# A change to a kernel

A Trainium2 kernel in Tile. Each change is traced through the code before it is run; then its result is given, and at the end why.

## The inputs

From the reference program:

~~~python
kernel_name = 'mk_gnn_ffn_d2_gnn_r8_2711c7'
~~~

The reference program's inputs, by name, type and shape:

~~~text
x: float32 [12500, 256]
src: int32 [212500]
dst: int32 [212500]
L0_gnn_W: float32 [256, 256]
L0_gnn_att_src: float32 [4, 64]
L0_gnn_att_dst: float32 [4, 64]
L0_gnn_bias: float32 [256]
L0_ffn_Wr: float32 [256, 8]
L0_ffn_br: float32 [8]
L0_ffn_W1: float32 [8, 256, 256]
L0_ffn_b1: float32 [8, 256]
L0_ffn_g1: float32 [8, 256]
L0_ffn_be1: float32 [8, 256]
L0_ffn_m1: float32 [8, 256]
L0_ffn_v1: float32 [8, 256]
L0_ffn_W2: float32 [8, 256, 256]
L0_ffn_b2: float32 [8, 256]
L0_ffn_g2: float32 [8, 256]
L0_ffn_be2: float32 [8, 256]
L0_ffn_m2: float32 [8, 256]
L0_ffn_v2: float32 [8, 256]
L0_ffn_Wo: float32 [8, 256, 256]
L0_ffn_bo: float32 [8, 256]
L1_gnn_W: float32 [256, 256]
L1_gnn_att_src: float32 [8, 32]
L1_gnn_att_dst: float32 [8, 32]
L1_gnn_bias: float32 [256]
L1_gnn_gamma: float32 [256]
L1_gnn_beta: float32 [256]
L1_ffn_W_gat: float32 [256, 16]
L1_ffn_att_src: float32 [4, 4]
L1_ffn_att_dst: float32 [4, 4]
L1_ffn_b_gat: float32 [16]
L1_ffn_ln_gamma: float32 [16]
L1_ffn_ln_beta: float32 [16]
L1_ffn_W1: float32 [4, 256, 512]
L1_ffn_b1: float32 [4, 512]
L1_ffn_W2: float32 [4, 512, 256]
L1_ffn_b2: float32 [4, 256]
L1_ffn_edge_index: int32 [2, 131072]
~~~

## The kernel

This version passes the check below. Parts that the changes do not touch are left out, as marked.

~~~python
from contextlib import ExitStack
import concourse.bass as bass
import concourse.tile as tile
from concourse import mybir
from concourse.bass import ds
F32 = mybir.dt.float32
F32R = mybir.dt.float32r
BF16 = mybir.dt.bfloat16
I32 = mybir.dt.int32
AF = mybir.ActivationFunctionType
ALU = mybir.AluOpType
AX = mybir.AxisListType
PSUM = bass.MemoryType.PSUM
DRAM = bass.MemoryType.DRAM
N = 12500
D = 256
P = 128
NT = 125
NTILE = N // NT
NPAIR = NTILE // 2
E0 = 212500
R0, C0 = 125, 1700
EG = 131072
RG, CG = 128, 1024
T0 = 18
TG = 17
NTG = 66
NTH = 104
FP = 64
BP = 2560
NEG = -1.0e30
PADV = 255.0
SB0, SBG = 100, 128
def window(ap, dims):
    return bass.AP(ap.tensor, ap.offset, dims, runtime_checks=ap.runtime_checks)
class Graph:
    def __init__(self, H, W, T, E, blk, nblk):
        self.H, self.W, self.T, self.E = H, W, T, E
        self.C = W // H
        self.ROW = W + 2 * H
        self.blk, self.nblk = blk, nblk
        self.eps_den = None
def build(tc, d, out, stop=None, force_slow=False):
    with ExitStack() as ctx:
        _build(ctx, tc, tc.nc, d, out, stop, force_slow)
def _build(ctx, tc, nc, d, out, stop, force_slow):
    v, s, pe, gp, sy = nc.vector, nc.scalar, nc.tensor, nc.gpsimd, nc.sync
    s.preload_act_table_set("natural_log_exp_and_others")
    cp = ctx.enter_context(tc.tile_pool(name="const", bufs=1))
    dr = ctx.enter_context(tc.tile_pool(name="dram", bufs=1, space=DRAM))
    g0 = Graph(4, D, T0, E0, SB0, E0 // SB0)
    g1 = Graph(8, D, T0, E0, SB0, E0 // SB0)
    g2 = Graph(4, 16, TG, EG, SBG, EG // SBG)
    g0.tab = dr.tile([N, g0.ROW], F32, name="tab0")
    g1.tab = dr.tile([N, g1.ROW], F32, name="tab1")
    g2.tab = dr.tile([N, g2.ROW], F32, name="tab2")
    g0.srcp = g1.srcp = dr.tile([E0 + BP], I32, name="srcp0")
    g0.dlp = g1.dlp = dr.tile([FP + E0 + BP], BF16, name="dlp0")
    g2.srcp = dr.tile([EG + BP], I32, name="srcp2")
    g2.dlp = dr.tile([FP + EG + BP], BF16, name="dlp2")
    dst2 = dr.tile([EG + P], I32, name="dst2")
    dst0p = dr.tile([E0 + P], I32, name="dst0p")
    g0.dsti = g1.dsti = dst0p
    g2.dsti = dst2
    x2d = dr.tile([N, D], F32, name="x2d")
    x3d = dr.tile([N, D], F32, name="x3d")
    xt3d = dr.tile([NPAIR + 1, P, 2 * 2 * NT], F32, name="xt3d")
    bmm = dr.tile([2, 4096], F32, name="bmm")
    scd = dr.tile([2, 2048], F32, name="scd")
    ident = cp.tile([P, P], F32, name="ident")
    anti = cp.tile([P, P], F32, name="anti")
    identb = cp.tile([P, P], BF16, name="identb")
    antib = cp.tile([P, P], BF16, name="antib")
    iorow_i = cp.tile([P, P], I32, name="iorow_i")
    iocol_i = cp.tile([P, 1], I32, name="iocol_i")
    gp.iota(iorow_i, pattern=[[1, P]], base=0, channel_multiplier=0)
    gp.iota(iocol_i, pattern=[[1, 1]], base=0, channel_multiplier=1)
    iorow = cp.tile([P, P], F32, name="iorow")
    iocol = cp.tile([P, 2], F32, name="iocol")
# ... lines 80 to 83 left out
    rcol = cp.tile([P, 1], F32, name="rcol")
# ... lines 85 to 88 left out
    ones = cp.tile([P, 1], F32, name="ones")
    v.memset(ones, 1.0)
    thr = cp.tile([P, 2], F32, name="thr")
    v.tensor_scalar(thr[:, 0:1], iocol[:, 0:1], float(NT), None, ALU.mult)
    v.tensor_scalar(thr[:, 1:2], iocol[:, 0:1], float(NT), float(NT), ALU.mult, ALU.add)
    zeros = cp.tile([P, T0], F32, name="zeros")
    v.memset(zeros, 0.0)
    flag0 = cp.tile([1, 1], I32, name="flag0")
    g0.rpi = g1.rpi = cp.tile([1, NTH], I32, name="rpi0")
    def bcast(pool, name, ap, n, rows=NT):
        t = pool.tile([rows, n], F32, name=name)
        sy.dma_start(t, ap.partition_broadcast(rows))
        return t
    def attw(pool, g, name, w, asrc, adst):
        H, W = g.H, g.W
        wc = pool.tile([P, 2, g.ROW], F32, name=f"wc{name}")
        sy.dma_start(wc[:, :, 0:W], w.rearrange("(k p) c -> p k c", p=P))
        with tc.tile_pool(name=f"attw{name}", bufs=1) as tp:
            ab = tp.tile([P, 2, W], F32, name="ab")
            sy.dma_start(ab[:, 0, :], asrc.rearrange("h c -> (h c)").partition_broadcast(P))
            sy.dma_start(ab[:, 1, :], adst.rearrange("h c -> (h c)").partition_broadcast(P))
            for k in range(2):
                for q in range(2):
                    pr = tp.tile([P, W], F32, name=f"pr{k}{q}")
# ... lines 113 to 117 left out
    def pads(g, pp):
        pi = pp.tile([P, BP // P], I32, name="pi")
        pb = pp.tile([P, FP], BF16, name="pb")
        v.memset(pi, 0)
        v.memset(pb, PADV)
        sy.dma_start(g.srcp[ds(g.E, BP)].rearrange("(p f) -> p f", p=P), pi)
        sy.dma_start(g.dlp[ds(FP + g.E, BP)].rearrange("(p f) -> p f", p=P), pb[:, : BP // P])
        sy.dma_start(g.dlp[0:FP].rearrange("(o f) -> o f", o=1), pb[0:1, :])
        return pi
    def local_numbers(g, pp, df, rows, cols):
        q = pp.tile([rows, cols], F32, name="q")
        big = 1.5 * 2.0**23
        v.tensor_scalar(q, df, 1.0 / (2 * NT), -0.498, ALU.mult, ALU.add)
        v.tensor_scalar(q, q, big, None, ALU.add)
        v.tensor_scalar(q, q, big, None, ALU.subtract)
        dl = pp.tile([rows, cols], BF16, name="dl")
        v.scalar_tensor_tensor(dl, q, -2.0 * NT, df, ALU.mult, ALU.add)
        sy.dma_start(g.dlp[ds(FP, g.E)].rearrange("(p f) -> p f", f=cols), dl)
    def row_starts(g, pp, pps, df, rows, cols, nt, name):
        cmp = pp.tile([rows, NTH], F32, name="cmp")
        thrr = pp.tile([P, NTH], F32, name="thrr")
        v.tensor_scalar(thrr, iorow[:, :NTH], float(NT), None, ALU.mult)
        v.tensor_scalar(cmp, thrr[:rows], df[:, cols - 1 : cols], None, ALU.is_gt)
        pr = pps.tile([P, 512], F32, name="mm")
        pe.matmul(pr[:NTH, 0:1], cmp, ones[:rows], start=True, stop=True)
        rf = pp.tile([NTH, 1], F32, name="rf")
        v.tensor_scalar(rf, pr[:NTH, 0:1], float(rows - 1), None, ALU.min)
        ri = pp.tile([NTH, 1], I32, name="ri")
        v.tensor_copy(ri, rf)
        rowi = pp.tile([NTH, cols], I32, name="rowi")
# ... lines 148 to 150 left out
        rowf = pp.tile([NTH, cols], F32, name="rowf")
        v.tensor_copy(rowf, rowi)
        cnt = pp.tile([NTH, 1], F32, name="cnt")
        v.tensor_scalar(rowf, rowf, thr[:NTH, 0:1], 0.0, ALU.is_lt, ALU.add, accum_out=cnt)
        rpc = pp.tile([NTH, 1], F32, name="rpc")
        v.scalar_tensor_tensor(rpc, rf, float(cols), cnt, ALU.mult, ALU.add)
        pr2 = pps.tile([P, 512], F32, name="mm")
        pe.matmul(pr2[0:1, :NTH], rpc, ident[:NTH, :NTH], start=True, stop=True)
        rpr = pp.tile([1, NTH], F32, name="rpr")
# ... lines 160 to 163 left out
        df1 = pp.tile([1, NTH], F32, name="df1")
        v.tensor_tensor(df1[:, :nt], rpr[:, 1 : nt + 1], rpr[:, 0:nt], ALU.subtract)
        ok = pp.tile([1, 4], F32, name="ok")
        mx = pp.tile([1, 2], F32, name="mx")
        v.tensor_reduce(mx[:, 0:1], df1[:, :nt], AX.X, ALU.max)
        v.tensor_scalar(ok[:, 0:1], mx[:, 0:1], win, None, ALU.is_le)
        df2 = pp.tile([1, NTH], F32, name="df2")
# ... lines 171 to 175 left out
    with tc.tile_pool(name="pre0", bufs=1) as pp, tc.tile_pool(name="pre0p", bufs=1, space=PSUM) as pps:
# ... lines 177 to 180 left out
        di = pp.tile([R0, C0], I32, name="di")
        sy.dma_start(di, d["dst"].rearrange("(p f) -> p f", f=C0))
        nx = pp.tile([R0, 1], I32, name="nx")
        v.memset(nx, N)
        sy.dma_start(nx[0 : R0 - 1], d["dst"].rearrange("(p f) -> p f", f=C0)[1:R0, 0:1])
        df = pp.tile([R0, C0 + 1], F32, name="df")
# ... lines 187 to 189 left out
        vio = pp.tile([R0, C0], F32, name="vio")
        viof = pp.tile([R0, 1], F32, name="viof")
        v.tensor_tensor(vio, df[:, 0:C0], df[:, 1 : C0 + 1], ALU.is_gt)
        v.tensor_reduce(viof, vio, AX.X, ALU.add)
        vps = pps.tile([1, 1], F32, name="vps")
# ... lines 195 to 197 left out
        okm = pp.tile([1, 1], F32, name="okm")
# ... lines 199 to 202 left out
    flag2 = cp.tile([1, 1], I32, name="flag2")
    g2.rpi = cp.tile([1, NTH], I32, name="rpi2")
    def sort_steps(pp, pps):
        ei = d["L1_ffn_edge_index"]
        esrc = pp.tile([P, CG], I32, name="esrc")
        edst = pp.tile([P, CG], I32, name="edst")
        sy.dma_start(esrc, ei[0].rearrange("(p f) -> p f", f=CG))
        sy.dma_start(edst, ei[1].rearrange("(p f) -> p f", f=CG))
        ka = pp.tile([P, CG], F32, name="ka")
        kb = pp.tile([P, CG], F32, name="kb")
# ... lines 213 to 215 left out
        sgn = pp.tile([P, 8], F32, name="sgn")
        bit = pp.tile([P, 1], I32, name="bit")
# ... lines 218 to 220 left out
        sgx = pp.tile([P, 8], F32, name="sgx")
        v.tensor_tensor(sgx[:, 0:6], sgn[:, 0:6], sgn[:, 1:7], ALU.mult)
        v.tensor_scalar(sgx[:, 7:8], sgn[:, 0:1], -1.0, None, ALU.mult)
        cur = [ka, kb]
        def negate(view, sc=-1.0):
            v.tensor_scalar(view, view, sc, None, ALU.mult)
        def stage(j):
            a, b = cur
            av = a.rearrange("p (n two w) -> p n two w", two=2, w=1 << j)
            bv = b.rearrange("p (n two w) -> p n two w", two=2, w=1 << j)
            v.tensor_tensor(bv[:, :, 0, :], av[:, :, 0, :], av[:, :, 1, :], ALU.min)
            v.tensor_tensor(bv[:, :, 1, :], av[:, :, 0, :], av[:, :, 1, :], ALU.max)
            cur.reverse()
        def turn():
            a, b = cur
            for hlf in range(2):
                pt = pps.tile([P, 512], F32, name="mm")
                for q in range(4):
                    c = (hlf * 4 + q) * P
                    pe.transpose(pt[:, q * P : (q + 1) * P], a[:, c : c + P], ident)
                s.copy(b[:, hlf * 512 : (hlf + 1) * 512], pt)
            cur.reverse()
# ... lines 243 to 274 left out
        df = pp.tile([RG, CG], F32, name="df")
# ... lines 276 to 281 left out
        okm = pp.tile([1, 1], F32, name="okm")
# ... lines 283 to 286 left out
    def rstd_of(sp, var, eps, name):
        sh = list(var.shape)
        vp = sp.tile(sh, F32, name=f"vp{name}")
        v.tensor_scalar(vp, var, eps, None, ALU.add)
        y = sp.tile(sh, F32, name=f"ry{name}")
        s.activation(y, vp, AF.Ln)
        s.activation(y, y, AF.Exp, scale=-0.5)
        t = sp.tile(sh, F32, name=f"rt{name}")
# ... lines 295 to 302 left out
    def layernorm(sp, xt, name):
        n = xt.shape[0]
        st = sp.tile([n, 6], F32, name=f"bst{name}")
        v.bn_stats(st, xt)
        mv = sp.tile([n, 2], F32, name=f"bmv{name}")
        v.bn_aggr(mv, st)
        y = rstd_of(sp, mv[:, 1:2], 1e-5, name)
        xn = sp.tile([n, D], F32, name=f"xn{name}")
        v.tensor_scalar(xn, xt, mv[:, 0:1], y, ALU.subtract, ALU.mult)
        return xn
    def turned(pm, xn):
        pt = pm.tile([P, 2, NT], F32, name="mm")
        for k in range(2):
            pe.transpose(pt[:, k, :], xn[:, k * P : (k + 1) * P], ident[:NT, :NT])
        return pt
    def table(sp, pm, g, wc, xT, i):
        pt = pm.tile([P, 512], F32, name="mm")
        for k in range(2):
            pe.matmul(pt[:NT, : g.ROW], xT[:, k, :], wc[:, k, :], start=(k == 0), stop=(k == 1))
        row = sp.tile([NT, g.ROW], F32, name="row", bufs=1)
        s.copy(row, pt[:NT, : g.ROW])
        sy.dma_start(g.tab[ds(i * NT, NT), :], row)
    def load_own(sp, g, i, bufs=None, name="own"):
        own = sp.tile([NT, g.ROW], F32, name=name, bufs=bufs)
        sy.dma_start(own, g.tab[ds(i * NT, NT), :])
        return own
    class Edges:
        def __init__(self, c, g, nt, ch, ring, wide, pu=2):
            self.g, self.nt, self.ch, self.wide = g, nt, ch, wide
            self.w = c.enter_context(tc.tile_pool(name="fw", bufs=2))
            self.r = c.enter_context(tc.tile_pool(name="fr", bufs=ring))
            self.po = c.enter_context(tc.tile_pool(name="fpo", bufs=1, space=PSUM))
            self.pc = c.enter_context(tc.tile_pool(name="fpc", bufs=1, space=PSUM))
            self.pu = c.enter_context(tc.tile_pool(name="fpu", bufs=pu, space=PSUM))
            self.ph = c.enter_context(tc.tile_pool(name="fph", bufs=1, space=PSUM))
            k = c.enter_context(tc.tile_pool(name="fk", bufs=1))
            H, T = g.H, g.T
            self.Q = [k.tile([P, 2, H, T], F32, name=f"Q{q}") for q in range(2)]
            self.z = [k.tile([P, 3 * H], F32, name=f"z{q}") for q in range(2)]
            self.fz = [k.tile([P, 3 * H], BF16, name=f"fz{q}") for q in range(2)]
            self.S = [k.tile([2 * H, P + 1], F32, name=f"S{q}") for q in range(2)]
            for q in range(2):
                v.memset(self.Q[q], NEG)
                v.memset(self.z[q], 0.0)
                v.memset(self.fz[q], 0.0)
                v.memset(self.S[q], NEG)
            self.cols = [(t, min(ch, T - t)) for t in range(0, T, ch)]
            self.chunks = [(i, q) for i in range(nt) for q in range(len(self.cols))]
            self.next = 0
            self.m = {}
            for _ in range(ring):
                self.gather()
        def gather(self):
            if self.next == len(self.chunks):
                return
            i, q = self.chunks[self.next]
            self.next += 1
            if q == 0:
                self.m[i] = self.pre(i)
            m, g = self.m[i], self.g
            H, T, W = g.H, g.T, g.W
            t0, n = self.cols[q]
            R = self.r.tile([P, self.ch, g.ROW], F32, name="R")
            for t in range(n):
                gp.indirect_dma_start(
                    out=R[:, t, :], out_offset=None, in_=g.tab[:, :],
                    in_offset=bass.IndirectOffsetOnAxis(ap=m["idx"][:, t0 + t : t0 + t + 1], axis=0))
            asc = m["asc"]
            s.copy(asc[:, 0, :, t0 : t0 + n], R[:, 0:n, W : W + H].rearrange("p t h -> p h t"))
            m["R"].append(R)
            if t0 + n == T:
                self.chain(m)
        def pre(self, i):
            g, w = self.g, self.w
            H, T, W, ROW = g.H, g.T, g.W, g.ROW
            par = i % 2
            m = dict(i=i, R=[])
            idx = w.tile([P, T + 1], I32, name="idx", bufs=3)
# ... lines 381 to 383 left out
            dlw = w.tile([P, T + 2], BF16, name="dlw")
            sy.dma_start(dlw, window(g.dlp[ds(st + (FP - 1), P * T + 2)], [[T, P], [1, T + 2]]))
            drow = w.tile([NT, P * T], BF16, name="drow")
# ... lines 387 to 389 left out
            prs = w.tile([NT, 3, 2 * H], BF16, name="prs")
            r1 = w.tile([NT, 2 * H], F32, name="r1")
# ... lines 392 to 397 left out
            aos = w.tile([P, 2, H, T], F32, name="aos")
            if self.wide:
                ao = self.po.tile([P, T, 3, 2 * H], F32, name="ao")
# ... lines 401 to 407 left out
            else:
                ao = self.po.tile([P, T, 2 * H], F32, name="ao")
# ... lines 410 to 413 left out
            nb = w.tile([P, T + 1], F32, name="nb")
            v.tensor_tensor(nb, dlw[:, 1 : T + 2], dlw[:, 0 : T + 1], ALU.not_equal)
            v.tensor_scalar(nb, nb, NEG, None, ALU.mult)
            nbm = w.tile([P, T], F32, name="nbm")
# ... lines 418 to 421 left out
            fm = w.tile([P, 2, T], F32, name="fm")
            v.tensor_tensor_scan(fm[:, 0, :], nb[:, 0:T], zeros[:, :T], 0.0, ALU.add, ALU.min)
            v.tensor_tensor_scan(fm[:, 1, :], nb[:, T:0:-1], zeros[:, :T], 0.0, ALU.add, ALU.min)
            ib = w.tile([P, 1], F32, name="ib")
# ... lines 426 to 430 left out
            pc = self.pc.tile([P, 2 * P + 2 * H], F32, name="pc")
            pe.matmul(pc[: 2 * H, 0:P], fz[:, 0 : 2 * H], identb, start=True, stop=False)
            pe.matmul(pc[: 2 * H, 0:P], fz[:, H : 3 * H], antib, start=False, stop=True)
            fs = w.tile([2 * H, P], BF16, name="fs")
            s.copy(fs, pc[: 2 * H, 0:P])
            es = w.tile([P, H, T], F32, name="es")
# ... lines 437 to 439 left out
            asc = w.tile([P, 2, H, T], F32, name="asc")
            m.update(idx=idx, own=own, oht=oht, aos=aos, fm=fm, fs=fs, pc=pc, es=es, asc=asc)
            return m
        def chain(self, m):
            g, w = self.g, self.w
            H, T, W, ROW = g.H, g.T, g.W, g.ROW
# ... lines 446 to 449 left out
            sc = w.tile([P, 2, H, T], F32, name="sc")
# ... lines 451 to 457 left out
            srv = w.tile([2 * H, P], F32, name="srv")
# ... lines 459 to 462 left out
            e2 = w.tile([P, 2, H, T], F32, name="e2")
# ... lines 464 to 467 left out
            seg = w.tile([P, H, T], F32, name="seg")
# ... lines 469 to 479 left out
        def sums(self, i):
            if i >= self.nt:
                return None, load_own(self.w, self.g, i, 2, "own_alone")
            g, w, m = self.g, self.w, self.m.pop(i)
            H, T, W, C = g.H, g.T, g.W, g.C
            ohs = []
            for t0, n in self.cols:
                po = self.ph.tile([P, 8, P], BF16, name="po")
                for t in range(n):
                    pe.transpose(po[:, t, :NT], m["oht"][:, :, t0 + t], identb[:NT, :NT])
                oh = w.tile([P, self.ch, NT], F32, name="oh", bufs=len(self.cols))
                s.copy(oh[:, 0:n, :], po[:, 0:n, :NT])
                ohs.append(oh)
            U = self.pu.tile([P, g.ROW], F32, name="U")
# ... lines 494 to 499 left out
            return U[:NT], m["own"]
    class SlowPools:
        def __init__(self, c):
            self.w = c.enter_context(tc.tile_pool(name="sw", bufs=1))
            self.p = c.enter_context(tc.tile_pool(name="sp", bufs=1, space=PSUM))
            k = c.enter_context(tc.tile_pool(name="sk", bufs=1))
            self.base = k.tile([P, 1], F32, name="base")
    def slow_ranges(g, c, name):
        k = c.enter_context(tc.tile_pool(name="srk", bufs=1))
        rng = k.tile([1, 2 * NTH], I32, name=f"rng{name}")
        nb, blk = g.nblk, g.blk
        rows = R0 if g is not g2 else RG
        per = nb // rows
        with tc.tile_pool(name="sr", bufs=1) as pp, tc.tile_pool(name="srp", bufs=1, space=PSUM) as pps:
            di = pp.tile([rows, per, blk], I32, name="di")
            sy.dma_start(di, g.dsti[0 : g.E].rearrange("(p a b) -> p a b", a=per, b=blk))
            df = pp.tile([rows, per, blk], F32, name="df")
            v.tensor_copy(df, di)
            for q, op in enumerate((ALU.max, ALU.min)):
                bm = pp.tile([rows, per], F32, name=f"bm{q}")
                v.tensor_reduce(bm, df, AX.X, op)
                sy.dma_start(bmm[q, 0:nb].rearrange("(p a) -> p a", a=per), bm)
            b1 = pp.tile([NTH, nb], F32, name="b1")
            b2 = pp.tile([NTH, nb], F32, name="b2")
            sy.dma_start(b1, bmm[0, 0:nb].partition_broadcast(NTH))
            sy.dma_start(b2, bmm[1, 0:nb].partition_broadcast(NTH))
            v.tensor_scalar(b1, b1, thr[:NTH, 0:1], None, ALU.is_ge)
            v.tensor_scalar(b2, b2, thr[:NTH, 1:2], None, ALU.is_lt)
            v.tensor_tensor(b1, b1, b2, ALU.mult)
            ii = pp.tile([NTH, nb], I32, name="ii")
            gp.iota(ii, pattern=[[1, nb]], base=0, channel_multiplier=0)
            io = pp.tile([NTH, nb], F32, name="io")
            v.tensor_copy(io, ii)
            lh = pp.tile([NTH, 2], F32, name="lh")
            v.scalar_tensor_tensor(b2, io, 1.0, b1, ALU.add, ALU.mult)
            v.tensor_reduce(lh[:, 1:2], b2, AX.X, ALU.max)
            v.tensor_scalar(io, io, -1.0, 8192.0, ALU.mult, ALU.add)
            v.tensor_tensor(b2, io, b1, ALU.mult)
            v.tensor_reduce(lh[:, 0:1], b2, AX.X, ALU.max)
            v.tensor_scalar(lh[:, 0:1], lh[:, 0:1], -1.0, 8192.0, ALU.mult, ALU.add)
            v.tensor_tensor(lh[:, 0:1], lh[:, 0:1], lh[:, 1:2], ALU.min)
            for q in range(2):
                pr = pps.tile([1, NTH], F32, name="pr")
                pe.matmul(pr, lh[:, q : q + 1], ident[:NTH, :NTH], start=True, stop=True)
                v.tensor_copy(rng[:, q * NTH : (q + 1) * NTH], pr)
        return rng
    def agg_slow(sl, g, i, rng, own):
        H, W, ROW, C, B = g.H, g.W, g.ROW, g.C, g.blk
        w = sl.w
        lo = nc.values_load(rng[0:1, ds(i, 1)], min_val=0, max_val=g.nblk - 1)
        hi = nc.values_load(rng[0:1, ds(i + NTH, 1)], min_val=0, max_val=g.nblk)
        nmx = w.tile([NT, H], F32, name="nmx")
        v.memset(nmx, NEG)
        acc = w.tile([NT, ROW], F32, name="acc")
        v.memset(acc, 0.0)
        def block(e):
            si = w.tile([B, 1], I32, name="si")
            sy.dma_start(si, g.srcp[ds(e * B, B)].rearrange("(p o) -> p o", o=1))
            di = w.tile([B, 1], I32, name="sdi")
            sy.dma_start(di, g.dsti[ds(e * B, B)].rearrange("(p o) -> p o", o=1))
            R = w.tile([B, ROW], F32, name="sR")
# ... lines 561 to 563 left out
            rel = w.tile([B, 1], F32, name="rel")
            v.tensor_copy(rel, di)
            v.tensor_tensor(rel, rel, sl.base[:B], ALU.subtract)
            oh = w.tile([B, NT], F32, name="soh")
            v.tensor_scalar(oh, iorow[:B, :NT], rel, None, ALU.is_equal)
            return R, oh
        with tc.For_i(lo, hi, 1) as e:
            R, oh = block(e)
            ohm = w.tile([B, NT], F32, name="ohm")
            v.tensor_scalar(ohm, oh, -NEG, NEG, ALU.mult, ALU.add)
            for h in range(H):
                X = w.tile([B, NT], F32, name="X")
                v.scalar_tensor_tensor(X, oh, R[:, W + h : W + h + 1], ohm, ALU.mult, ALU.add)
                px = sl.p.tile([NT, B], F32, name="px")
                pe.transpose(px, X, ident[:B, :B])
                mx = w.tile([NT, 1], F32, name="smx")
# ... lines 580 to 582 left out
        adm = w.tile([NT, 2 * H], F32, name="adm")
# ... lines 584 to 587 left out
        es = w.tile([NT, H], F32, name="es")
# ... lines 589 to 592 left out
        with tc.For_i(lo, hi, 1) as e:
            R, oh = block(e)
            pt = sl.p.tile([NT, B], F32, name="px")
            pe.transpose(pt, oh, ident[:B, :B])
            ohT = w.tile([NT, B], F32, name="ohT")
            v.tensor_copy(ohT, pt)
            pa = sl.p.tile([B, 2 * H], F32, name="pa")
            pe.matmul(pa, ohT, adm, start=True, stop=True)
            ee = w.tile([B, H], F32, name="ee")
# ... lines 602 to 608 left out
            pu = sl.p.tile([NT, W + H], F32, name="spu")
            pe.matmul(pu, oh, R[:, 0 : W + H], start=True, stop=True)
            v.tensor_tensor(acc[:, 0 : W + H], acc[:, 0 : W + H], pu, ALU.add)
        return acc
    def normalised(sp, g, U, own):
        H, W, ROW, C = g.H, g.W, g.ROW, g.C
        dw = sp.tile([NT, 2 * H], F32, name="dw")
        s.copy(dw, U[:, W:ROW])
        ws = sp.tile([NT, H], F32, name="ws")
        v.scalar_tensor_tensor(ws, dw[:, 0:H], 0.0, dw[:, H : 2 * H], ALU.is_equal, ALU.add)
        tot = sp.tile([NT, H], F32, name="tot")
        v.tensor_tensor(tot, dw[:, 0:H], ws, ALU.add)
        if g.eps_den:
            v.tensor_scalar(tot, tot, g.eps_den, None, ALU.add)
        v.reciprocal(tot, tot)
        y = sp.tile([NT, W], F32, name=f"y{W}", bufs=1)
        yv = y.rearrange("p (h c) -> p h c", h=H)
        v.tensor_tensor(yv, own[:, 0:W].rearrange("p (h c) -> p h c", h=H), ws.unsqueeze(2).to_broadcast([NT, H, C]), ALU.mult)
        v.tensor_tensor(y, y, U[:, 0:W], ALU.add)
        v.tensor_tensor(yv, yv, tot.unsqueeze(2).to_broadcast([NT, H, C]), ALU.mult)
        return y
    def split(eng, hi, lo, x):
        s.copy(hi, x)
        eng.tensor_tensor(lo, x, hi, ALU.subtract)
    def mm3(ps, wh, wl, xh, xl, first, last):
        pe.matmul(ps, wh, xh, start=first, stop=False)
        pe.matmul(ps, wh, xl, start=False, stop=False)
        pe.matmul(ps, wl, xh, start=False, stop=last)
    E8 = 8
    wA = ctx.enter_context(ExitStack())
    wp = wA.enter_context(tc.tile_pool(name="wp", bufs=1))
    WF = []
    for n in ("W1", "W2", "Wo"):
        WF.append((wp.tile([P, E8, 2, D], F32R, name=f"{n}h"), wp.tile([P, E8, 2, D], F32R, name=f"{n}l")))
    Wrh = wp.tile([P, 2, E8], F32R, name="Wrh")
    Wrl = wp.tile([P, 2, E8], F32R, name="Wrl")
    bo = wp.tile([E8, D], F32, name="bo")
# ... lines 646 to 650 left out
    with ExitStack() as c0:
        k0 = c0.enter_context(tc.tile_pool(name="k0", bufs=1))
        sp = c0.enter_context(tc.tile_pool(name="p0", bufs=2))
        pm = c0.enter_context(tc.tile_pool(name="p0p", bufs=2, space=PSUM))
        pw = c0.enter_context(tc.tile_pool(name="p0w", bufs=1, space=PSUM))
        wc0 = attw(k0, g0, "0", d["L0_gnn_W"], d["L0_gnn_att_src"], d["L0_gnn_att_dst"])
        def ffn0_weights():
            wr = k0.tile([P, 2, E8], F32, name="wr")
            sy.dma_start(wr, d["L0_ffn_Wr"].rearrange("(k p) e -> p k e", p=P))
            split(v, Wrh, Wrl, wr)
            for l in "12":
                ld = {}
                for q in ("b", "g", "be", "m", "v"):
                    t = k0.tile([16, P], F32, name=f"{q}{l}")
# ... lines 665 to 672 left out
                pt = pw.tile([P, 16], F32, name="ptw")
                pe.transpose(pt, ld["b"], ident[:16, :16])
                sb = wp.tile([P, 16], F32, name=f"shift{l}")
# ... lines 676 to 678 left out
            for l, n in enumerate(("W1", "W2", "Wo")):
                wf = k0.tile([P, E8, 2, D], F32, name="wf")
                sy.dma_start(wf, d[f"L0_ffn_{n}"].rearrange("e (k p) c -> p e k c", p=P))
                if l < 2:
                    sb = k0.tile([P, E8, D], F32, name="sbb")
# ... lines 684 to 690 left out
        GR = 4
        work = ffn0_weights()
        for q in range(NTILE // GR):
            x4 = sp.tile([NT, GR, D], F32, name="x4")
            sy.dma_start(x4, d["x"][ds(q * GR * NT, GR * NT), :].rearrange("(a p) c -> p a c", p=NT))
            st = sp.tile([NT, GR, 6], F32, name="st4")
            mv = sp.tile([NT, GR, 2], F32, name="mv4")
# ... lines 698 to 701 left out
            row = sp.tile([NT, GR, g0.ROW], F32, name="row4")
            for a in range(GR):
                v.tensor_scalar(x4[:, a], x4[:, a], mv[:, a, 0:1], r4[:, a : a + 1], ALU.subtract, ALU.mult)
            for b in range(0, GR, 2):
                pt = pm.tile([P, 2, 2, NT], F32, name="pt")
# ... lines 707 to 709 left out
                xT = sp.tile([P, 2, 2, NT], F32, name="xT")
                s.copy(xT, pt)
                for a in range(2):
                    pt = pm.tile([P, 512], F32, name="pr")
                    for k in range(2):
                        pe.matmul(pt[:NT, : g0.ROW], xT[:, a, k, :], wc0[:, k, :], start=(k == 0), stop=(k == 1))
                    if a == 0:
                        v.tensor_copy(row[:, b + a], pt[:NT, : g0.ROW])
                    else:
                        s.copy(row[:, b + a], pt[:NT, : g0.ROW])
            sy.dma_start(g0.tab[ds(q * GR * NT, GR * NT), :].rearrange("(a p) c -> p a c", p=NT), row)
            next(work, None)
        for _ in work:
            pass
    def softmax8(sp, lg):
        mx = sp.tile([NT, 1], F32, name="gmx")
        v.tensor_reduce(mx, lg, AX.X, ALU.max)
        v.tensor_scalar(mx, mx, -1.0, None, ALU.mult)
        ex = sp.tile([NT, E8], F32, name="gex")
        sm = sp.tile([NT, 1], F32, name="gsm")
        s.activation(ex, lg, AF.Exp, bias=mx, accum_out=sm)
        v.reciprocal(sm, sm)
        v.tensor_scalar(ex, ex, sm, None, ALU.mult)
        return ex
    def phase1_edges(sp, pm, pr, agg):
        xh = sp.tile([P, 2, 2 * NT], F32R, name="xh")
        xl = sp.tile([P, 2, 2 * NT], F32R, name="xl")
        x1 = []
        for k in range(2):
            i = pr * 2 + k
            xt = sp.tile([NT, D], F32, name="xt")
            sy.dma_start(xt, d["x"][ds(i * NT, NT), :])
            U, own = agg(i)
            y = normalised(sp, g0, U, own)
            v.tensor_tensor(xt, xt, bias0, ALU.add)
            xr = sp.tile([NT, D], F32, name="x1", bufs=4)
            v.tensor_tensor(xr, xt, y, ALU.add)
            xn = layernorm(sp, xr, "a")
            pt = turned(pm, xn)
            split(v, xh[:, :, k * NT : (k + 1) * NT], xl[:, :, k * NT : (k + 1) * NT], pt)
            x1.append(xr)
        return xh, xl, x1
    def phase1_nodes(sp, pm, pr, xh, xl, x1):
        gw = []
        for k in range(2):
            kk = slice(k * NT, (k + 1) * NT)
            pg = pm.tile([P, 512], F32, name="mm")
            for c in range(2):
                mm3(pg[:NT, :E8], xh[:, c, kk], xl[:, c, kk], Wrh[:, c, :], Wrl[:, c, :], c == 0, c == 1)
            lg = sp.tile([NT, E8], F32, name="lg")
            v.tensor_tensor(lg, pg[:NT, :E8], brb, ALU.add)
            w = softmax8(sp, lg)
            gw.append(w)
            pw = pm.tile([P, 512], F32, name="mm")
            pe.transpose(pw[:E8, :NT], w, ident[:NT, :NT])
            wT = sp.tile([E8, NT], F32, name="wT")
            s.copy(wT, pw[:E8, :NT])
            pb = pm.tile([P, 512], F32, name="mm")
            pe.matmul(pb[:NT, :D], wT, bo, start=True, stop=True)
            v.tensor_tensor(x1[k], x1[k], pb[:NT, :D], ALU.add)
        def hidden(e, l, hh, hl):
            wh, wl = WF[l]
            ps = pm.tile([P, 2, 2 * NT], F32, name="mm")
            hf = sp.tile([P, 2, 2 * NT], F32, name="hf")
            for j in range(2):
                jj = slice(j * P, (j + 1) * P)
                for c in range(2):
                    mm3(ps[:, j], wh[:, e, c, jj], wl[:, e, c, jj], hh[:, c, :], hl[:, c, :], c == 0, c == 1)
                s.activation(hf[:, j], ps[:, j], AF.Relu, bias=shifts[l][:, 2 * e + j : 2 * e + j + 1])
            nh = sp.tile([P, 2, 2 * NT], F32R, name="hh", bufs=4)
            nl = sp.tile([P, 2, 2 * NT], F32R, name="hl", bufs=4)
            split(v, nh, nl, hf)
            return nh, nl
        def outer(e, hh, hl):
            wh, wl = WF[2]
            for k in range(2):
                kk = slice(k * NT, (k + 1) * NT)
                po = pm.tile([P, 512], F32, name="mm")
                for c in range(2):
                    mm3(po[:NT, :D], hh[:, c, kk], hl[:, c, kk], wh[:, e, c, :], wl[:, e, c, :], c == 0, c == 1)
                v.scalar_tensor_tensor(x1[k], po[:NT, :D], gw[k][:, e : e + 1], x1[k], ALU.mult, ALU.add)
        h1, h2 = {}, {}
        for e in range(E8 + 2):
            if e < E8:
                h1[e] = hidden(e, 0, xh, xl)
            if 1 <= e <= E8:
                h2[e - 1] = hidden(e - 1, 1, *h1.pop(e - 1))
            if e >= 2:
                outer(e - 2, *h2.pop(e - 2))
        for k in range(2):
            i = pr * 2 + k
            sy.dma_start(x2d[ds(i * NT, NT), :], x1[k])
            xn = layernorm(sp, x1[k], "a")
            xTk = sp.tile([P, 2, NT], F32, name="xTk", bufs=1)
            s.copy(xTk, turned(pm, xn))
            table(sp, pm, g1, wc1, xTk, i)
    def stepped(sl, g, rng):
        def f(i):
            own = load_own(sl.w, g, i)
            u = agg_slow(sl, g, i, rng, own)
            v.tensor_scalar(sl.base, sl.base, float(NT), None, ALU.add)
            return u, own
        return f
    fl0 = nc.values_load(flag0[0:1, 0:1], min_val=0, max_val=1)
    with tc.If(fl0 > 0) as cmp:
        with ExitStack() as c:
            sp = c.enter_context(tc.tile_pool(name="s1", bufs=2))
            pm = c.enter_context(tc.tile_pool(name="pm1", bufs=4, space=PSUM))
            ed = Edges(c, g0, NTILE, 6, 5, True, 1)
            prev = None
            for pr in range(NPAIR + 1):
                cur = phase1_edges(sp, pm, pr, ed.sums) if pr < NPAIR else None
                if prev is not None:
                    phase1_nodes(sp, pm, pr - 1, *prev)
                prev = cur
    with cmp.Else():
        with ExitStack() as c:
            rng = slow_ranges(g0, c, "0")
            sl = SlowPools(c)
            sp = c.enter_context(tc.tile_pool(name="s1", bufs=2))
            pm = c.enter_context(tc.tile_pool(name="pm1", bufs=3, space=PSUM))
            v.memset(sl.base, 0.0)
            with tc.For_i(0, NPAIR, 1) as pr:
                phase1_nodes(sp, pm, pr, *phase1_edges(sp, pm, pr, stepped(sl, g0, rng)))
    wA.close()
    def dump(xd):
        with tc.tile_pool(name="dbg", bufs=2) as sp:
            for i in range(NTILE):
                t = sp.tile([NT, D], F32, name="t")
                sy.dma_start(t, xd[ds(i * NT, NT), :])
                sy.dma_start(out[ds(i * NT, NT), :], t)
    if stop == "p1":
        return dump(x2d)
    E4 = 4
    w1 = ctx.enter_context(tc.tile_pool(name="w1", bufs=1))
    V1 = [w1.tile([P, E4, 2, 512], F32R, name=f"V1{q}") for q in "hl"]
    V2 = [w1.tile([P, E4, 4, D], F32R, name=f"V2{q}") for q in "hl"]
    b2 = w1.tile([E4, D], F32, name="b2")
    b1 = w1.tile([P, 16], F32, name="b1")
    lt = w1.tile([NT, E4, E4], F32, name="lt")
# ... lines 850 to 852 left out
    def ffn1_weights(pp, pps):
        sy.dma_start(b2, d["L1_ffn_b2"])
        t = pp.tile([16, P], F32, name="b1t")
        sy.dma_start(t, d["L1_ffn_b1"].rearrange("e (j p) -> (e j) p", p=P))
        pt = pps.tile([P, 512], F32, name="mm")
# ... lines 858 to 863 left out
        for vt, n in ((V1, "L1_ffn_W1"), (V2, "L1_ffn_W2")):
            for e in range(E4):
                wf = pp.tile([P, 1024], F32, name="wf")
                src = d[n][e].rearrange("(k p) c -> p k c", p=P)
                sy.dma_start(wf.rearrange("p (k c) -> p k c", k=src.shape[1]), src)
                split(v, vt[0][:, e].rearrange("p k c -> p (k c)"), vt[1][:, e].rearrange("p k c -> p (k c)"), wf)
                yield
    def phase2_constants(pool):
        k = {}
        k["wc2"] = attw(pool, g2, "2", d["L1_ffn_W_gat"], d["L1_ffn_att_src"], d["L1_ffn_att_dst"])
        for q in ("bias", "gamma", "beta"):
            k[q] = bcast(pool, q, d[f"L1_gnn_{q}"], D)
        return k
    def phase2_tile(sp, pm, k, i, half, pair, agg):
        xt = sp.tile([NT, D], F32, name="xt")
        sy.dma_start(xt, x2d[ds(i * NT, NT), :])
        U, own = agg(i)
        y = normalised(sp, g1, U, own)
        v.tensor_tensor(y, y, k["bias"], ALU.add)
        yn = layernorm(sp, y, "a")
        v.tensor_tensor(yn, yn, k["gamma"], ALU.mult)
        v.tensor_tensor(xt, xt, k["beta"], ALU.add)
        x3 = sp.tile([NT, D], F32, name="x3")
        v.tensor_tensor(x3, xt, yn, ALU.add)
        sy.dma_start(x3d[ds(i * NT, NT), :], x3)
        xn = layernorm(sp, x3, "a")
        xTk = sp.tile([P, 2, NT], F32, name="xTk", bufs=1)
        s.copy(xTk, turned(pm, xn))
        sy.dma_start(
            xt3d[ds(pair, 1)].rearrange("o p (c a f) -> (o p) c a f", c=2, a=2)[:, :, half, :], xTk)
        table(sp, pm, g2, k["wc2"], xTk, i)
    fl0 = nc.values_load(flag0[0:1, 0:1], min_val=0, max_val=1)
    with tc.If(fl0 > 0) as cmp:
        with ExitStack() as c:
            kk = phase2_constants(c.enter_context(tc.tile_pool(name="k2", bufs=1)))
            sp = c.enter_context(tc.tile_pool(name="s2", bufs=2))
            pp = c.enter_context(tc.tile_pool(name="t2", bufs=1))
            pm = c.enter_context(tc.tile_pool(name="pm2", bufs=3, space=PSUM))
# ... lines 902 to 914 left out
    with cmp.Else():
        with ExitStack() as c:
            with tc.tile_pool(name="t2", bufs=1) as pp, tc.tile_pool(name="pm2", bufs=3, space=PSUM) as pm:
# ... lines 918 to 923 left out
            kk = phase2_constants(c.enter_context(tc.tile_pool(name="k2", bufs=1)))
            sp = c.enter_context(tc.tile_pool(name="s2", bufs=2))
            pm = c.enter_context(tc.tile_pool(name="pm2", bufs=3, space=PSUM))
# ... lines 927 to 933 left out
    def gates(sp, g, U, own):
        if U is None:
            y = sp.tile([NT, 16], F32, name="y16", bufs=1)
            v.tensor_scalar(y, own[:, 0:16], 1.0 / (1.0 + g.eps_den), None, ALU.mult)
        else:
            y = normalised(sp, g, U, own)
        v.tensor_tensor(y, y, bgat, ALU.add)
        st = sp.tile([NT, 6], F32, name="gst")
        v.bn_stats(st, y)
        mv = sp.tile([NT, 2], F32, name="gmv")
        v.bn_aggr(mv, st)
        r = rstd_of(sp, mv[:, 1:2], 1e-5, "g")
        v.tensor_scalar(y, y, mv[:, 0:1], r, ALU.subtract, ALU.mult)
        v.tensor_tensor(y, y, lng, ALU.mult)
        v.tensor_tensor(y, y, lnb, ALU.add)
        sco = sp.tile([NT, E4], F32, name="sco")
        v.tensor_reduce(sco, y.rearrange("p (h e) -> p e h", h=4), AX.X, ALU.add)
        v.tensor_scalar(sco, sco, 0.25, None, ALU.mult)
        sa = sco.unsqueeze(2).to_broadcast([NT, E4, E4])
        sb = sco.unsqueeze(1).to_broadcast([NT, E4, E4])
        gt = sp.tile([NT, E4, E4], F32, name="gt")
        eq = sp.tile([NT, E4, E4], F32, name="eq")
        v.tensor_tensor(gt, sb, sa, ALU.is_gt)
        v.tensor_tensor(eq, sb, sa, ALU.is_equal)
        v.tensor_tensor(eq, eq, lt, ALU.mult)
        v.tensor_tensor(gt, gt, eq, ALU.add)
        rk = sp.tile([NT, E4], F32, name="rk")
        v.tensor_reduce(rk, gt, AX.X, ALU.add)
        mx = sp.tile([NT, 1], F32, name="gmx")
        v.tensor_reduce(mx, sco, AX.X, ALU.max)
        v.tensor_scalar(mx, mx, -1.0, None, ALU.mult)
        ex = sp.tile([NT, E4], F32, name="gex4")
        s.activation(ex, sco, AF.Exp, bias=mx)
        v.scalar_tensor_tensor(ex, rk, 1.5, ex, ALU.is_lt, ALU.mult)
        sm = sp.tile([NT, 1], F32, name="gsm")
        v.tensor_reduce(sm, ex, AX.X, ALU.add)
        v.reciprocal(sm, sm)
        v.tensor_scalar(ex, ex, sm, None, ALU.mult)
        return ex
    def phase3_gates(sp, pm, pr, agg):
        acc, gw = [], []
        for k in range(2):
            i = pr * 2 + k
            xt = sp.tile([NT, D], F32, name="xt", bufs=6)
            sy.dma_start(xt, x3d[ds(i * NT, NT), :])
            U, own = agg(i)
            w = gates(sp, g2, U, own)
            wk = sp.tile([NT, E4], F32, name="wk", bufs=6)
            v.tensor_copy(wk, w)
            gw.append(wk)
            pw = pm.tile([P, 512], F32, name="mm")
            pe.transpose(pw[:E4, :NT], w, ident[:NT, :NT])
            wT = sp.tile([E4, NT], F32, name="wT")
            s.copy(wT, pw[:E4, :NT])
            pb = pm.tile([P, 512], F32, name="mm")
            pe.matmul(pb[:NT, :D], wT, b2, start=True, stop=True)
            v.tensor_tensor(xt, xt, pb[:NT, :D], ALU.add)
            acc.append(xt)
        return acc, gw
    def phase3_nodes(sp, pm, pr, acc, gw):
        xT = sp.tile([P, 2, 2 * NT], F32, name="xTp")
        sy.dma_start(xT, xt3d[ds(pr, 1)].rearrange("o p (c f) -> (o p) c f", c=2))
        xh = sp.tile([P, 2, 2 * NT], F32R, name="xh")
        xl = sp.tile([P, 2, 2 * NT], F32R, name="xl")
        split(v, xh, xl, xT)
        for e in range(E4):
            hf = sp.tile([P, 4, 2 * NT], F32, name="hf")
            hh = sp.tile([P, 4, 2 * NT], F32R, name="hh")
            hl = sp.tile([P, 4, 2 * NT], F32R, name="hl")
            for jp in range(2):
                ps = pm.tile([P, 2, 2 * NT], F32, name="mm")
# ... lines 1005 to 1012 left out
            for k in range(2):
                kk = slice(k * NT, (k + 1) * NT)
                po = pm.tile([P, 512], F32, name="mm")
# ... lines 1016 to 1020 left out
    flb = cp.tile([1, 1], I32, name="flagb")
    v.tensor_tensor(flb, flag0, flag2, ALU.mult)
    fl2 = nc.values_load(flb[0:1, 0:1], min_val=0, max_val=1)
    with tc.If(fl2 > 0) as cmp:
        with ExitStack() as c:
            sp = c.enter_context(tc.tile_pool(name="s3", bufs=2))
            pm = c.enter_context(tc.tile_pool(name="pm3", bufs=3, space=PSUM))
# ... lines 1028 to 1040 left out
    with cmp.Else():
        with ExitStack() as c:
            rng = slow_ranges(g2, c, "2")
            sl = SlowPools(c)
            sp = c.enter_context(tc.tile_pool(name="s3", bufs=2))
            pm = c.enter_context(tc.tile_pool(name="pm3", bufs=3, space=PSUM))
# ... lines 1047 to 1049 left out
_INS = [
# ... lines 1051 to 1057 left out
def kernel(**inputs):
# ... lines 1059 to 1063 left out
    for name in _INS:
        a = np.ascontiguousarray(inputs[name])
        arrays[f"in_{name}"] = a
        d[name] = nc.dram_tensor(f"in_{name}", a.shape, mybir.dt.from_np(a.dtype), kind="ExternalInput").ap()
    out = nc.dram_tensor("out", (N, D), F32, kind="ExternalOutput").ap()
# ... lines 1069 to 1073 left out
~~~

## The check

Each version is built for the chip and then run in the instruction-level simulator with its race detector on. The run must end, and the outputs must be finite and agree with the reference within bounds. A version can fail by a data race, a semaphore race, a deadlock, NaN or inf, wrong values, a read of memory that it has not written, or a refusal by the build. The simulator fills memory that was never written with NaN and refuses most reads of bytes that still belong to an earlier tile. Tile gives a tile its slot at its first write; tiles of one tag take their slots in the order in which the code first writes them, while other ready work may be reordered; a deadlock over slots is found when the kernel is built.

## Change 1, to the kernel above

~~~diff
--- before.py
+++ after.py
@@ -490,6 +490,7 @@
                 oh = w.tile([P, self.ch, NT], F32, name="oh", bufs=len(self.cols))
                 s.copy(oh[:, 0:n, :], po[:, 0:n, :NT])
                 ohs.append(oh)
+            yield
             U = self.pu.tile([P, g.ROW], F32, name="U")
             for (t0, n), R, oh in zip(self.cols, m["R"], ohs):
                 Rh = R[:, 0:n, 0:W].rearrange("p t (h c) -> p t h c", h=H)
@@ -497,6 +498,7 @@
                 for t in range(n):
                     pe.matmul(U[:NT], oh[:, t, :], R[:, t, :], start=(t0 + t == 0), stop=(t0 + t == T - 1))
                 self.gather()
+                yield
             return U[:NT], m["own"]
     class SlowPools:
         def __init__(self, c):
@@ -610,7 +612,7 @@
             pe.matmul(pu, oh, R[:, 0 : W + H], start=True, stop=True)
             v.tensor_tensor(acc[:, 0 : W + H], acc[:, 0 : W + H], pu, ALU.add)
         return acc
-    def normalised(sp, g, U, own):
+    def normalised(sp, g, U, own, y=None):
         H, W, ROW, C = g.H, g.W, g.ROW, g.C
         dw = sp.tile([NT, 2 * H], F32, name="dw")
         s.copy(dw, U[:, W:ROW])
@@ -621,7 +623,8 @@
         if g.eps_den:
             v.tensor_scalar(tot, tot, g.eps_den, None, ALU.add)
         v.reciprocal(tot, tot)
-        y = sp.tile([NT, W], F32, name=f"y{W}", bufs=1)
+        if y is None:
+            y = sp.tile([NT, W], F32, name=f"y{W}", bufs=1)
         yv = y.rearrange("p (h c) -> p h c", h=H)
         v.tensor_tensor(yv, own[:, 0:W].rearrange("p (h c) -> p h c", h=H), ws.unsqueeze(2).to_broadcast([NT, H, C]), ALU.mult)
         v.tensor_tensor(y, y, U[:, 0:W], ALU.add)
@@ -734,25 +737,21 @@
     def phase1_edges(sp, pm, pr, agg):
         xh = sp.tile([P, 2, 2 * NT], F32R, name="xh")
         xl = sp.tile([P, 2, 2 * NT], F32R, name="xl")
-        x1 = []
+        x1, gw = [], []
         for k in range(2):
             i = pr * 2 + k
+            kk = slice(k * NT, (k + 1) * NT)
             xt = sp.tile([NT, D], F32, name="xt")
             sy.dma_start(xt, d["x"][ds(i * NT, NT), :])
-            U, own = agg(i)
-            y = normalised(sp, g0, U, own)
+            U, own = yield from agg(i)
+            xr = sp.tile([NT, D], F32, name="x1", bufs=5)
+            normalised(sp, g0, U, own, xr)
             v.tensor_tensor(xt, xt, bias0, ALU.add)
-            xr = sp.tile([NT, D], F32, name="x1", bufs=4)
-            v.tensor_tensor(xr, xt, y, ALU.add)
+            v.tensor_tensor(xr, xr, xt, ALU.add)
             xn = layernorm(sp, xr, "a")
-            pt = turned(pm, xn)
-            split(v, xh[:, :, k * NT : (k + 1) * NT], xl[:, :, k * NT : (k + 1) * NT], pt)
+            split(v, xh[:, :, kk], xl[:, :, kk], turned(pm, xn))
             x1.append(xr)
-        return xh, xl, x1
-    def phase1_nodes(sp, pm, pr, xh, xl, x1):
-        gw = []
-        for k in range(2):
-            kk = slice(k * NT, (k + 1) * NT)
+            yield
             pg = pm.tile([P, 512], F32, name="mm")
             for c in range(2):
                 mm3(pg[:NT, :E8], xh[:, c, kk], xl[:, c, kk], Wrh[:, c, :], Wrl[:, c, :], c == 0, c == 1)
@@ -766,7 +765,10 @@
             s.copy(wT, pw[:E8, :NT])
             pb = pm.tile([P, 512], F32, name="mm")
             pe.matmul(pb[:NT, :D], wT, bo, start=True, stop=True)
-            v.tensor_tensor(x1[k], x1[k], pb[:NT, :D], ALU.add)
+            v.tensor_tensor(xr, xr, pb[:NT, :D], ALU.add)
+            yield
+        return xh, xl, x1, gw
+    def phase1_experts(sp, pm, xh, xl, x1, gw):
         def hidden(e, l, hh, hl):
             wh, wl = WF[l]
             ps = pm.tile([P, 2, 2 * NT], F32, name="mm")
@@ -796,19 +798,35 @@
                 h2[e - 1] = hidden(e - 1, 1, *h1.pop(e - 1))
             if e >= 2:
                 outer(e - 2, *h2.pop(e - 2))
+            yield
+    def phase1_rows(sp, pm, pr, x1):
         for k in range(2):
             i = pr * 2 + k
             sy.dma_start(x2d[ds(i * NT, NT), :], x1[k])
             xn = layernorm(sp, x1[k], "a")
             xTk = sp.tile([P, 2, NT], F32, name="xTk", bufs=1)
             s.copy(xTk, turned(pm, xn))
+            yield
             table(sp, pm, g1, wc1, xTk, i)
+            yield
+    def done(gen):
+        while True:
+            try:
+                next(gen)
+            except StopIteration as e:
+                return e.value
+    def woven(*gens):
+        todo = sorted((lo + (hi - lo) * (q + 1) / n, j) for j, (g, n, lo, hi) in enumerate(gens) for q in range(n))
+        for _, j in todo:
+            next(gens[j][0], None)
+        return [done(g[0]) for g in gens]
     def stepped(sl, g, rng):
         def f(i):
             own = load_own(sl.w, g, i)
             u = agg_slow(sl, g, i, rng, own)
             v.tensor_scalar(sl.base, sl.base, float(NT), None, ALU.add)
             return u, own
+            yield
         return f
     fl0 = nc.values_load(flag0[0:1, 0:1], min_val=0, max_val=1)
     with tc.If(fl0 > 0) as cmp:
@@ -816,12 +834,13 @@
             sp = c.enter_context(tc.tile_pool(name="s1", bufs=2))
             pm = c.enter_context(tc.tile_pool(name="pm1", bufs=4, space=PSUM))
             ed = Edges(c, g0, NTILE, 6, 5, True, 1)
-            prev = None
-            for pr in range(NPAIR + 1):
-                cur = phase1_edges(sp, pm, pr, ed.sums) if pr < NPAIR else None
-                if prev is not None:
-                    phase1_nodes(sp, pm, pr - 1, *prev)
-                prev = cur
+            state = {}
+            none = iter(())
+            for pr in range(NPAIR + 2):
+                ed_ = phase1_edges(sp, pm, pr, ed.sums) if pr < NPAIR else none
+                ex = phase1_experts(sp, pm, *state[pr - 1]) if 1 <= pr <= NPAIR else none
+                ro = phase1_rows(sp, pm, pr - 2, state.pop(pr - 2)[2]) if pr >= 2 else none
+                state[pr] = woven((ed_, 12, 0.0, 0.9), (ex, 10, 0.0, 1.0), (ro, 4, 0.0, 0.4))[0]
     with cmp.Else():
         with ExitStack() as c:
             rng = slow_ranges(g0, c, "0")
@@ -830,7 +849,9 @@
             pm = c.enter_context(tc.tile_pool(name="pm1", bufs=3, space=PSUM))
             v.memset(sl.base, 0.0)
             with tc.For_i(0, NPAIR, 1) as pr:
-                phase1_nodes(sp, pm, pr, *phase1_edges(sp, pm, pr, stepped(sl, g0, rng)))
+                st = done(phase1_edges(sp, pm, pr, stepped(sl, g0, rng)))
+                done(phase1_experts(sp, pm, *st))
+                done(phase1_rows(sp, pm, pr, st[2]))
     wA.close()
     def dump(xd):
         with tc.tile_pool(name="dbg", bufs=2) as sp:
@@ -877,7 +898,7 @@
     def phase2_tile(sp, pm, k, i, half, pair, agg):
         xt = sp.tile([NT, D], F32, name="xt")
         sy.dma_start(xt, x2d[ds(i * NT, NT), :])
-        U, own = agg(i)
+        U, own = done(agg(i))
         y = normalised(sp, g1, U, own)
         v.tensor_tensor(y, y, k["bias"], ALU.add)
         yn = layernorm(sp, y, "a")
@@ -976,7 +997,7 @@
             i = pr * 2 + k
             xt = sp.tile([NT, D], F32, name="xt", bufs=6)
             sy.dma_start(xt, x3d[ds(i * NT, NT), :])
-            U, own = agg(i)
+            U, own = done(agg(i))
             w = gates(sp, g2, U, own)
             wk = sp.tile([NT, E4], F32, name="wk", bufs=6)
             v.tensor_copy(wk, w)
~~~

### Trace

1. Hunks in order.
- `sums` becomes a generator: one `yield` before `U`, one per chunk after `self.gather()`.
- `normalised` gains `y=None`; a caller may supply the output tile.
- `phase1_edges` is a generator. Tag `x1` goes from 4 to 5 slots, `normalised` writes straight into `xr`, and the gate work (`pg`, `lg`, `softmax8`, `pw`, `wT`, `pb`) moves into it. It returns `gw` too.
- `phase1_nodes` splits into `phase1_experts` (reads `xh`, `xl`, `x1`, `gw`) and `phase1_rows` (x2d, `xTk`, `table`).
- `done` and `woven` are new, and `stepped` yields after its return.
- The fast driver runs three stages per round: edges(pr), experts(pr-1), rows(pr-2).
- The slow driver and the calls in phases 2 and 3 go through `done`.

2. Do the generator counts fit? g0 has T = 18 and `ch` = 6, so `cols` has 3 entries, and `sums` yields 1 + 3 = 4 times. Per k, edges yields 4 + 1 + 1 = 6, so 12 in all, which equals the 12 given to `woven`. Twelve `next` calls stop at the twelfth yield, and `done` then receives `return xh, xl, x1, gw`. Experts yields E8 + 2 = 10 and rows 4, both matching. No return value is swallowed by `next(..., None)`.

3. Does the driver index correctly? Round 0 runs edges(0) only. Round 1 runs edges(1) and experts on `state[0]`. Round 2 adds rows on `state.pop(0)[2]`. Round 25 runs edges(25), experts on 24 and rows on 23. Round 50 has no edges, experts on `state[49]`, rows on 48; `done(none)` gives None. Round 51 has rows on `state.pop(49)[2]` only. Each pair passes through all three stages once.

4. The weave positions: edges call c is placed at 0.075c, experts step e at 0.1(e+1), rows call r at 0.1r. In edges, calls 1 to 4 are `sums` for k=0, call 5 does `normalised` through `split`, call 6 the gates; calls 7 to 12 repeat this for k=1. The first k=0 gates of a round stand at 0.45, after experts e=0..3 and before e=4..9. The k=1 gates stand at 0.9.

5. Do five `x1` slots suffice, with three pairs alive? The first write of `xr` for k=0 is in call 5, at 0.375. The last read of pair pr-2 is the layernorm for k=1 in rows call 3, at 0.3. At the new write only pair pr-1 is still needed, so four slots are enough and five leave one spare. This closes on the position of rows call 3.

6. `xh` and `xl` have 2 slots. Pair pr is written at 0.375 of round pr; pair pr-1 is being read by experts; pair pr-2 was last read by `hidden(e, 0, xh, xl)` at e=7 of round pr-1. Two generations coexist, so two slots hold.

7. Is the in-place output sound? `normalised(sp, g0, U, own, xr)` first writes `yv` from `own` and `ws`, filling all 256 columns, then adds `U[:, 0:W]`, then scales. `xt` plus `bias0` is added last. All bytes of `xr` are written before any read, and VectorE has one PSUM input per instruction. SBUF size: tag `x1` grows by 1 KiB and phase 1 loses its `y256` tile of 1 KiB, so the total is level.

8. What holds `gw` across rounds? `w = softmax8(sp, lg)` and `gw.append(w)`. `softmax8` is printed whole: `ex = sp.tile([NT, E8], F32, name="gex")`, no `bufs`, and `sp` is pool `s1` with `bufs=2`. Tag `gex` therefore has 2 slots and each pair fills both. Formerly both were written and consumed inside one `phase1_nodes` call. Now they are written in round pr and read in round pr+1 by `outer`: `gw[k][:, e : e + 1]`.

9. Trace of round 1. Round 0 left gex(0,0) and gex(0,1) in the two slots. Experts on pair 0 read them at steps e=2..9. At 0.45, edges(1) call 6 issues `s.activation(ex, lg, AF.Exp, bias=mx, accum_out=sm)`, the first write of gex(1,0). It needs gex(0,0) released, hence `outer(7)` for k=0, in step e=9 at 1.0. So the first write stands before, in the code, the last read of the tile it replaces.

10. Can the scheduler escape by taking later ready work? Step e=9 needs `po = pm.tile([P, 512], F32, name="mm")`, and steps e=4..8 need more `mm` tiles. Tiles of one tag are first written in code order. Right after gex(1,0), call 6 has `pw = pm.tile([P, 512], F32, name="mm")`, first written by `pe.transpose(pw[:E8, :NT], w, ...)`, which reads gex(1,0). That `mm` tile stands ahead of every `mm` tile of steps e=4..9.

11. The ring: gex(1,0) waits for `outer(7)` of pair 0; `outer(7)` waits for its `mm` tile; that tile's first write comes after `pw`'s; `pw` waits for `w`, which is gex(1,0). A spare PSUM slot does not help, because the order of first writes within `mm`, not the count of 4, is what blocks. The cycle holds for any schedule, already at pr=1. Without it, k=1 at 0.9 would meet the same, since e=9 is still ahead.

12. Remaining places. `gsm` and `gmx` are used within one call. `xTk` and `row`, one slot each, are read soon after their write by `table` or its store. `U` with one bank is written in calls 2 to 4 and emptied in call 5, before call 8 writes the next. PSUM is 4 + 4 banks as before. The slow branch runs its stages one after another, so its two `gex` tiles are consumed within the trip. Phase 3 copies `w` into `wk` with 6 slots, so its gates do not hold `gex4`. Parts of `sums`, `pre` and `chain` are left out; the ring does not pass through them.

13. Weighing: indexing, counts, `x1` and `xh` are sound. The one fault is the lifetime of `gex`, now spanning a round with only two slots, interlocked with the code order of tag `mm`. It is certain and met while the fast branch is scheduled, before any value can be computed. The forecast is a slot deadlock reported when the kernel is built.

Verdict before the run: it deadlocks (chance of passing: 4 in 100).

### Result

The version deadlocked.

~~~text
DeadlockException: Deadlock detected!
Tile gex_3140 (needed by I-3142, InstActivation from kernel.py::733) is waiting for a slot of tag 'gex' (without tag= or offset=, a tile's tag is its name) of pool 's1' (bufs=2); all of that tag's slots are held by gex_2432, gex_2699.
Tile own_4928 (needed by I-4929, InstDMACopy from kernel.py::327) is waiting for a slot of tag 'own' (without tag= or offset=, a tile's tag is its name) of pool 'fw' (bufs=3); all of that tag's slots are held by own_3370, own_3890, own_4408.
Tile xt_5284 (needed by I-5285, InstDMACopy from kernel.py::745) is waiting for a slot of tag 'xt' (without tag= or offset=, a tile's tag is its name) of pool 's1' (bufs=2); all of that tag's slots are held by xt_4246, xt_4735.
Tile x1_4624 (needed by I-4632, InstTensorTensor from kernel.py::629) is waiting for a slot of tag 'x1' (without tag= or offset=, a tile's tag is its name) of pool 's1' (bufs=5); all of that tag's slots are held by x1_2387, x1_2654, x1_3039, x1_3586, x1_4071.
Tile idx_5950 (needed by I-5951, InstTensorCopy from kernel.py::381) is waiting for a slot of tag 'idx' (without tag= or offset=, a tile's tag is its name) of pool 'fw' (bufs=3); all of that tag's slots are held by idx_4392, idx_4912, idx_5430.
Tile po_5295 (needed by I-5296, InstMatmult from kernel.py::489) is waiting for a slot of tag 'po' (without tag= or offset=, a tile's tag is its name) of pool 'fph' (bufs=1); all of that tag's slots are held by po_5286.
Tile oh_5293 (needed by I-5294, InstTensorCopy from kernel.py::491) is waiting for a slot of tag 'oh' (without tag= or offset=, a tile's tag is its name) of pool 'fw' (bufs=3); all of that tag's slots are held by oh_4744, oh_4753, oh_4762.
Tile drow_5444 (needed by I-5445, InstDMACopy from kernel.py::387) is waiting for a slot of tag 'drow' (without tag= or offset=, a tile's tag is its name) of pool 'fw' (bufs=2); all of that tag's slots are held by drow_4406, drow_4926.
[cut]
~~~

## Trying a fix

Step 11 found this ring: `gex_3140` is gex(1,0), and the holders `gex_2432` and `gex_2699` are pair 0's two gates. Two pairs now overlap, so the tag needs four slots. The other printed waits are consequences; the message is cut.

~~~diff
--- before.py
+++ after.py
@@ -729,5 +729,5 @@
         v.tensor_reduce(mx, lg, AX.X, ALU.max)
         v.tensor_scalar(mx, mx, -1.0, None, ALU.mult)
-        ex = sp.tile([NT, E8], F32, name="gex")
+        ex = sp.tile([NT, E8], F32, name="gex", bufs=4)
         sm = sp.tile([NT, 1], F32, name="gsm")
         s.activation(ex, lg, AF.Exp, bias=mx, accum_out=sm)
~~~

With four slots gex(1,0) and gex(1,1) take free ones. gex(2,0) then replaces gex(0,0), whose last `outer` stands in round 1, earlier in the code. The five `x1` slots reopen through `phase1_rows`, which runs before the next first write. The cost is two more tiles of eight fp32 values, 64 bytes per partition, in an SBUF total whose slack is unprinted. A second ring through left-out lines is the smaller risk. Chance of passing: 90 in 100.

The patched version passed the check.

The pass confirms that four `gex` slots end the deadlock, and that neither the added 64 bytes per partition nor a second ring stops the check; the patched version was not run on a chip. It does not show how much SBUF is left. The patch cures the fault: no order is added, and the three-stage weave stays whole. It gives up only that memory.

## Why change 1 failed

The rule that decides the case comes from the check's text: tiles of one tag are first written in the order in which the code writes them. So the gates' `pw` cannot be passed by the later `mm` tiles of the experts. Before the change, `phase1_nodes` both made and consumed the two `gex` tiles, and the next pair's Exp stood after all those reads.

On a chip. The build stops while the instructions are being ordered, so no program exists and nothing reaches a chip.

The trace in hindsight. The forecast was right, by the real cause; steps 8 to 11 decided it.

Recounted: 12, 10 and 4 yields; edges call 5 at 0.375 and rows call 3 at 0.3, so four `x1` slots would do. The five held `x1` tiles in the message do not contradict step 5, since the stall keeps pair 0 alive. Three `gex` slots would not be enough: the k=1 gates at 0.9 still stand before `outer(7)` at 1.0, as step 11 notes.

Step 1 words one point loosely: in `stepped` the `yield` after `return u, own` is not reached and only makes `f` a generator.

The patched version changes only `gex`, so the slots of `x1`, `xh` and `U` hold in the check as the trace counted them. Step 12 set aside the unseen lines of `sums`, `pre` and `chain`; the decision does not rest on them.

To carry over. When a kernel is cut into stages that run a round apart, count every tile handed across the round, including those made inside helpers, against its tag's slots. Then check whether the next tile's first write precedes the old one's last read in the code, and whether another tag's order stops that read from running first.
